# A change to a kernel

A Trainium2 kernel in Tile for eight cores. Each change is traced through the code before it is run; then its result is given, and at the end why.

## The inputs

From the reference program:

~~~python
kernel_name = 'mk_conv_preact_d1_conv_nchw256_e9570a'
_drawn_inputs = setup_float32
def setup_float32(seed: int = 0):
    np.random.seed(seed)
    _w = jnp.asarray
    def _rec_inputs():
        import jax
        import jax.numpy as jnp
        _gk = jax.random.key(0)
        x = -7.109e-05 + 0.9999 * jax.random.normal(jax.random.fold_in(_gk, 1), (16, 256, 128, 128), jnp.float32)
        return x
    x = _rec_inputs()
    def _L0_conv_setup():
        import jax, jax.numpy as jnp
        import numpy as np
        POS_IDX = np.array([0, 2, 4, 10, 14, 20, 22, 24])
        NEG_IDX = np.array([6, 7, 8, 11, 13, 16, 17, 18])
        def _build_rpdc_kernel(weight):
            C = weight.shape[0]
            w = weight.reshape(C, 1, 9)
            tap = w[:, :, 1:]
            buf = jnp.zeros((C, 1, 25), dtype=weight.dtype)
            buf = buf.at[:, :, POS_IDX].set(tap)
            buf = buf.at[:, :, NEG_IDX].set(-tap)
            return buf.reshape(C, 1, 5, 5)
        key = jax.random.key(0)
        kx, kw = jax.random.split(key)
        x = jax.random.normal(kx, (16, 256, 128, 128), dtype=jnp.float32)
        weight = jax.random.normal(kw, (256, 1, 3, 3), dtype=jnp.float32) * 0.1
        return {'x': x, 'weight': weight}
    _L0_conv_all = _L0_conv_setup()
    _L0_conv_in = {k: v for k, v in _L0_conv_all.items() if k in ('weight', )}
    del _L0_conv_all
    return {
        "x": x,
        "L0_conv_weight": _L0_conv_in["weight"],
    }
def setup_float32(seed=0):
    import zlib
    import numpy as np
    out = dict(_drawn_inputs(seed))
    spreads = {}
    factors = {}
    for name, (base, spread) in spreads.items():
        noise = np.random.default_rng([zlib.crc32(name.encode()), seed]).standard_normal(out[name].shape)
        drawn = base * np.exp(spread * noise) if base else spread * noise
        out[name] = jnp.asarray(drawn.astype(out[name].dtype))
    for name, factor in factors.items():
        out[name] = (out[name] * factor).astype(out[name].dtype)
    return out
def setup_inputs():
    return {k: jnp.asarray(v).astype(jnp.bfloat16) for k, v in setup_float32(0).items()}
~~~

## The kernel

This version passes the check below.

~~~python
import ml_dtypes
import numpy as np
import concourse.bass as bass
from concourse import mybir
from concourse.libnrt import ArmIdentity, get_dma_mask_from_physical, logical_to_physical_core_id
BF16 = mybir.dt.bfloat16
F32 = mybir.dt.float32
ALU = mybir.AluOpType
ACTF = mybir.ActivationFunctionType
N_CORES = 8
PHASES = 4
EXTRA0 = 29
OWN0 = 28
RANKS = ((4, 1, 5), (2, 6, 3, 7), (7,))
FIRST = (4, 0)
DEPTH = (5, 3, 3)
NX = 5
OWN = 5
IMAGE_STEPS = 2
EARLY = 3
NM = 11
PITCH = 66
BAND = NM * PITCH
SLOTS = [
    (None, None, 0, (4, 6, 1)),
    (None, None, 3, (5,)),
    (1, 0, 1, (6, 1)),
    (1, 0, 2, (7, 2)),
    (1, 0, 3, (8, 3)),
    (None, None, 2, (2, 7)),
    (0, 1, 1, (1, 6)),
    (0, 1, 2, (2, 7)),
    (0, 1, 3, (3, 8)),
    (None, None, 1, (4,)),
    (None, None, 4, (5, 8, 3)),
]
POS_IDX = [0, 2, 4, 10, 14, 20, 22, 24]
NEG_IDX = [6, 7, 8, 11, 13, 16, 17, 18]
TERM = {(1, i // 5 - 2, i % 5): t + 1 for t, i in enumerate(POS_IDX)}
TERM.update({(-1, i // 5 - 2, i % 5): t + 1 for t, i in enumerate(NEG_IDX)})
def _band_runs():
    left = set()
    for m, (ain, aout, dxi, taps) in enumerate(SLOTS):
        for t in taps:
            hits = [(sg, s) for s in (0, -1, 1) for sg in (1, -1)
                    if TERM.get((sg, 2 * s + (0 if ain is None else ain - aout), dxi)) == t]
            assert len(hits) == 1
            left.add((hits[0][0], m * PITCH + 1 - hits[0][1], t))
    assert len(left) == 22
    runs = []
    while left:
        best = None
        for a in sorted(left):
            for b in sorted(left):
                if b[0] == a[0] and b[1] > a[1] and b[2] > a[2]:
                    run, dc, dt = [a, b], b[1] - a[1], b[2] - a[2]
                    while (a[0], run[-1][1] + dc, run[-1][2] + dt) in left:
                        run.append((a[0], run[-1][1] + dc, run[-1][2] + dt))
                    if best is None or len(run) > len(best):
                        best = run
        best = best or [min(left)]
        two = len(best) > 1
        runs.append((best[0][0], best[0][1], best[1][1] - best[0][1] if two else 1,
                     best[0][2], best[1][2] - best[0][2] if two else 1, len(best)))
        left -= set(best)
    return runs
def input_shard_spec():
    return {}
def _credit_signals(ranks):
    table = [()] * 128
    for base in range(0, 128, 8):
        core = [logical_to_physical_core_id(base + r) for r in range(8)]
        table[core[0]] = tuple((core[r], r + 3 if r < 5 else r + 7) for r in ranks)
    return tuple(table)
CREDITS = tuple(_credit_signals(sorted(ranks)) for ranks in RANKS)
def _identity():
    return np.tile(np.eye(64, dtype=np.float32), (2, 1)).astype(ml_dtypes.bfloat16)
def kernel(tc, ins, outs):
    nc = tc.nc
    x, wt, out = ins["x"], ins["L0_conv_weight"], outs[0]
    xv = x.rearrange("b (g q c) (h a) w -> g b (c h) q (a w)", q=4, c=2, a=2)
    ov = out.rearrange("b c (h a) w -> b h c (a w)", a=2)
    from contextlib import ExitStack
    with ExitStack() as es:
        pool = lambda name, bufs, **kw: es.enter_context(tc.tile_pool(name=name, bufs=bufs, **kw))
        const = pool("const", 1)
        rpool = pool("recv", 1)
        wpool = pool("wpool", 2)
        wxpool = pool("wxpool", 1)
        xpool = pool("xpool", 1)
        npool = pool("npool", 1)
        spool = pool("spool", 3)
        small = pool("small", 4)
        dpool = pool("dpool", PHASES, space=bass.MemoryType.DRAM)
        pconv = pool("pconv", 3, space=bass.MemoryType.PSUM)
        pstat = pool("pstat", 1, space=bass.MemoryType.PSUM)
        wrev = const.tile([128, 4 * BAND], BF16, name="wrev")
        ident_d = nc.inline_tensor(_identity(), name="identity")
        ident = const.tile([128, 64], BF16, name="ident")
        wraw = const.tile([2, 32, 4, 9], BF16, name="wraw")
        def group_index(eng):
            pid = eng.partition_id()
            idx = (2 * pid + 3) % 7
            return pid, idx, idx + (OWN0 - 3) * (pid == 0)
        nc.scalar.dma_start(out=wraw[:].rearrange("c g q t -> c (g q) t"), in_=wt.rearrange("(j c) o kh kw -> c j (o kh kw)", c=2))
        nc.scalar.dma_start(out=ident[:], in_=ident_d[:, :])
        psp, isp, g0sp = group_index(nc.sync)
        eps = const.tile([128, 1], F32, name="eps")
        nc.vector.memset(eps[:], 1e-5)
        ones = const.tile([128, 128], F32, name="ones")
        nc.vector.memset(ones[:], 1.0 / 128.0)
        zeros = const.tile([128, 512], BF16, name="zeros")
        nc.vector.memset(zeros[:], 0.0)
        bands = [const.tile([2, 62 + 4 * BAND + 2], BF16, name=f"band{i}") for i in range(2)]
        nc.vector.memset(bands[0][:], 0.0)
        pdv, idv, g0dv = group_index(nc.vector)
        recv = [[rpool.tile([128, len(RANKS[t]), 2048], BF16, name=f"recv{t}_{d}") for d in range(DEPTH[t])] for t in range(len(RANKS))]
        xbuf = [xpool.tile([128, 2, 4, 256], BF16, name=f"xt{i}") for i in range(NX)]
        xn = []
        for i in range(2):
            t = npool.tile([128, 4, 2, 2, 132], BF16, name=f"xn{i}")
            nc.gpsimd.memset(t[:, :, :, :, 0:2], 0.0)
            nc.gpsimd.memset(t[:, :, :, :, 130:132], 0.0)
            xn.append(t)
        steps = []
        for ph in range(PHASES):
            for i in range(8):
                steps.append((ph, i))
                if ph and i % 3 == 1 and len(steps) > 10 and sum(j == PHASES for j, _ in steps) < 8:
                    steps.append((PHASES, sum(j == PHASES for j, _ in steps)))
        assert len(steps) == 40 and all(j == 0 for j, _ in steps[:8])
        def load(k, images=(0, 1), when=None):
            j, i = steps[k]
            xt = xbuf[k % NX]
            for b in images:
                if j == PHASES:
                    src, cond = xv[bass.ds(isp + (EXTRA0 - FIRST[0]), 1), 2 * i + b], has_extra
                elif j == 0:
                    src, cond = xv[bass.ds(g0sp, 1), 2 * i + b], when
                else:
                    src, cond = xv[bass.ds(isp + 7 * j, 1), 2 * i + b], not0
                src = src.rearrange("o p q e -> (o p) q e")
                for q in ((slice(0, 2), slice(2, 4)) if (k, b) == (0, 0) else (slice(0, 4),)):
                    for e in ((slice(0, 256),) if j == 0 else (slice(0, 128), slice(128, 256))):
                        nc.sync.dma_start(out=xt[:, b, q, e], in_=src[:, q, e], cond=cond)
        load(0)
        is0 = nc.sync.snap(psp == 0)
        not0 = nc.sync.snap(psp > 0)
        has_extra = nc.sync.snap((psp > 0) * (isp >= OWN0 - EXTRA0 + FIRST[0]))
        warm = const.tile([128, 1], F32, name="warm")
        nc.scalar.activation(out=warm[:], in_=eps[:], func=ACTF.Sqrt)
        runs = _band_runs()
        width = 62 + 4 * BAND + 2
        def fill_band(j, reverse=False):
            g = g0dv if j == 0 else idv + (7 * j if j < PHASES else EXTRA0 - FIRST[0])
            for sg, col, dc, tap, dt, n in runs:
                band = bands[int(reverse)][:]
                at, step = 62 + col, 1
                if reverse:
                    at, step = width - 1 - at, -1
                dst = bass.AP(tensor=band.tensor, offset=band.offset + at,
                              ap=[list(band.ap[0]), [2 * BAND * step, 2], [BAND * step, 2], [dc * step, n]])
                src = wraw[:, bass.ds(g, 1)].rearrange("c g (l p) t -> c p (g l) t", l=2)[:, :, :, tap:tap + (n - 1) * dt + 1:dt]
                nc.vector.tensor_scalar(out=dst, in0=src, scalar1=float(sg), scalar2=None, op0=ALU.mult)
        def weight_tile(j):
            return (wxpool.tile([128, 4, NM, PITCH], BF16, name="wx") if j == PHASES else
                    wpool.tile([128, 4, NM, PITCH], BF16, name="wm"))
        def spread_band(wtile, p):
            n = 2 * BAND
            for c in range(2):
                row = bands[0][c:c + 1, 0:n]
                src = bass.AP(tensor=row.tensor, offset=row.offset + 63 + p * n, ap=[list(row.ap[0]), [-1, 64], [1, n]])
                nc.sync.dma_start(out=wtile[64 * c:64 * c + 64, 2 * p:2 * p + 2].rearrange("p q m e -> p (q m e)"), in_=src)
        def copy_band():
            copy = dpool.tile([2, width], BF16, name="band_copy")
            nc.sync.dma_start(out=copy[:], in_=bands[1][:])
            return copy
        def spread_reversed(copy, cond, cs):
            for c in cs:
                row = copy[c:c + 1]
                src = bass.AP(tensor=row.tensor, offset=row.offset + 1, ap=[[1, 64], [1, 4 * BAND]])
                nc.sync.dma_start(out=wrev[64 * c:64 * c + 64, :], in_=src, cond=cond)
        def turn_band(wtile, p):
            r = wrev[:]
            src = bass.AP(tensor=r.tensor, offset=r.offset + 4 * BAND - 1 - p * BAND, ap=[list(r.ap[0]), [-1, BAND]])
            nc.vector.tensor_copy(wtile[:, p].rearrange("p m e -> p (m e)"), src)
        bst, mvs, scs = {}, {}, {}
        def stats_half(k, b, h):
            xt = xbuf[k % NX]
            if h == 0:
                bst[k, b] = small.tile([128, 2, 6], F32, name="st")
            nc.vector.bn_stats(out=bst[k, b][:, h, :], in_=xt[:, b, 2 * h:2 * h + 2, :].rearrange("p q e -> p (q e)"))
        def stats_aggregate(k, b):
            if b == 0:
                mvs[k] = small.tile([128, 2, 2], F32, name="mv")
            nc.vector.bn_aggr(out=mvs[k][:, b, :], in_=bst.pop((k, b))[:].rearrange("p h s -> p (h s)"))
        def stats_image(k, b):
            stats_half(k, b, 0)
            stats_half(k, b, 1)
            stats_aggregate(k, b)
        def stats_sum(k):
            mv = mvs[k]
            msq = small.tile([128, 2], F32, name="msq")
            nc.vector.tensor_tensor(out=msq[:], in0=mv[:, :, 0], in1=mv[:, :, 0], op=ALU.mult)
            nc.vector.tensor_tensor(out=mv[:, :, 1], in0=mv[:, :, 1], in1=msq[:], op=ALU.add)
            ps = pstat.tile([128, 2, 2], F32, name="ps_small")
            nc.tensor.matmul(ps[:].rearrange("p b s -> p (b s)"), ones[:], mv[:].rearrange("p b s -> p (b s)"), start=True, stop=True)
            return ps
        def stats_scale(k, ps):
            gs = small.tile([128, 2, 2], F32, name="gs")
            nc.vector.tensor_copy(gs[:].rearrange("p b s -> p (b s)"), ps[:].rearrange("p b s -> p (b s)"))
            sc = scs[k] = small.tile([128, 2, 2], F32, name="sc")
            nc.vector.tensor_tensor(out=sc[:, :, 0], in0=gs[:, :, 0], in1=gs[:, :, 0], op=ALU.mult)
            nc.vector.tensor_tensor(out=sc[:, :, 0], in0=gs[:, :, 1], in1=sc[:, :, 0], op=ALU.subtract)
            nc.scalar.activation(out=sc[:, :, 1], in_=sc[:, :, 0], func=ACTF.Sqrt, bias=eps[:, 0:1], scale=1.0)
            nc.vector.reciprocal(sc[:, :, 0], sc[:, :, 1])
            nc.vector.scalar_tensor_tensor(out=sc[:, :, 1], in0=gs[:, :, 0], scalar=-1.0, in1=sc[:, :, 0], op0=ALU.mult, op1=ALU.mult)
        def image_sum(k, b):
            mv = mvs[k][:, b]
            nc.vector.scalar_tensor_tensor(out=mv[:, 1:2], in0=mv[:, 0:1], scalar=mv[:, 0:1], in1=mv[:, 1:2], op0=ALU.mult, op1=ALU.add)
            ps = pstat.tile([128, 2], F32, name="ps_small")
            nc.tensor.matmul(ps[:], ones[:], mv, start=True, stop=True)
            return ps
        def image_scale(k, b, ps):
            if b == 0:
                scs[k] = small.tile([128, 2, 2], F32, name="sc")
            sc = scs[k][:, b]
            nc.vector.tensor_scalar(out=sc[:, 0:1], in0=ps[:, 0:1], scalar1=ps[:, 0:1], scalar2=ps[:, 1:2], op0=ALU.mult, op1=ALU.subtract)
            nc.scalar.activation(out=sc[:, 1:2], in_=sc[:, 0:1], func=ACTF.Sqrt, bias=eps[:, 0:1], scale=-1.0)
            nc.vector.reciprocal(sc[:, 0:1], sc[:, 1:2])
            nc.vector.tensor_scalar(out=sc[:, 1:2], in0=ps[:, 0:1], scalar1=sc[:, 0:1], scalar2=-1.0, op0=ALU.mult, op1=ALU.mult)
        def normalise(k, images=(0, 1), pieces=(slice(0, 4),)):
            xk, xt, sc = xn[k % 2], xbuf[k % NX], scs[k]
            for b in images:
                for q in pieces:
                    nc.vector.tensor_scalar(out=xk[:, q, b, :, 2:130], in0=xt[:, b, q].rearrange("p q (a w) -> p q a w", a=2),
                                            scalar1=sc[:, b, 0:1], scalar2=sc[:, b, 1:2], op0=ALU.mult, op1=ALU.add)
        def conv_mat(k, m, o, c, q, b, lane):
            P = slice(64 * c, 64 * c + 64)
            if m < 0:
                lhsT, rhs = ident[P, :], xbuf[k % NX][P, b, q, :].rearrange("p (a w) -> p a w", a=2)
            else:
                ain, aout, dxi, _ = SLOTS[m]
                lhsT, xk = weights[steps[k][0]][P, 2 * (q % 2) + q // 2, m, 0:64], xn[k % 2]
                if ain is None:
                    rhs = xk[P, q, b, :, dxi:dxi + 128]
                else:
                    o, rhs = o[:, aout, :], xk[P, q, b, ain, dxi:dxi + 128]
            nc.tensor.matmul(o, lhsT, rhs, start=(m == -1), stop=(m == NM - 1), tile_position=(64 * c, 64 * lane))
        def conv_pair(k, pc, hq):
            for q2 in range(2):
                for m in range(-1, NM):
                    for c in range(2):
                        for b in range(2):
                            conv_mat(k, m, pc[64 * b:64 * b + 64, c, q2], c, 2 * hq + q2, b, b)
        def conv_image(k, pc, hq, b, mats):
            for m in mats:
                for c in range(2):
                    for q2 in range(2):
                        conv_mat(k, m, pc[64 * q2:64 * q2 + 64, c, 0], c, hq + 2 * q2, b, q2)
        def evacuate(stage, hq, pc):
            nc.scalar.activation(out=stage[:, 2 * hq:2 * hq + 2].rearrange("p q c e -> p c q e"),
                                 in_=pc[:].rearrange("p c q a w -> p c q (a w)"), func=ACTF.Identity)
        def evacuate_image(stage, hq, b, pc):
            nc.scalar.activation(out=stage[:, 2 * b + hq], in_=pc[:, :, 0].rearrange("p c a w -> p c (a w)"), func=ACTF.Identity)
        count = [0, 0, 0]
        def back(k, stage):
            j, i = steps[k]
            jobs = []
            for half in ((0, 1) if k < IMAGE_STEPS else (None,)):
                for t in ((0, 2) if j == PHASES else (0, 1)):
                    if t == 2 and i < OWN:
                        continue
                    ranks = RANKS[t]
                    n = count[t] - (half == 1)
                    count[t] = n + 1
                    d = n % DEPTH[t]
                    slot = recv[t][d]
                    inc = None
                    if n >= DEPTH[t] and half != 1:
                        inc = cc.remote_sem_update_broadcast(credit[t][d], signals=CREDITS[t], release=[slot[:]]).ins.remote_sem_inc()
                    jobs.append((half, t, d, slot, inc, ranks, second[t][k] if half == 1 else arrived[t][d]))
            rows = lambda half: slice(0, 128) if half is None else slice(64 * half, 64 * half + 64)
            for arm in tc.SwitchCoreId([mybir.EngineType.Pool], n=128):
                r = arm.logical % 8
                base = arm.logical - r
                p0 = logical_to_physical_core_id(base)
                pa0 = ArmIdentity(p0, n=128).pa
                if k == 0 and r == 0:
                    cc.wait_entry_barrier(synchronizes=[])
                for half, t, d, slot, inc, ranks, sem in jobs:
                    if inc is not None:
                        cc.wait_inc(credit[t][d], inc, block_collective=True)
                    if r == 0:
                        tot = (1 if half is None else 4 if (k, half) == (0, 0) else 2) * sum(get_dma_mask_from_physical(logical_to_physical_core_id(base + o), p0).bit_count() for o in ranks)
                        cc.wait_inc(sem, tot, acquire=[slot[rows(half)]])
                    elif r in ranks:
                        s, mask = RANKS[t].index(r), get_dma_mask_from_physical(arm.pa.phys, p0)
                        flat = stage[:].rearrange("p q c e -> p (q c e)")
                        if half is None:
                            parts = [(slot[:, s], flat)]
                        else:
                            n = 512 if (k, half) == (0, 0) else 1024
                            parts = [(slot[rows(half), s, 1024 * l + e:1024 * l + e + n],
                                      flat[64 * l:64 * l + 64, 1024 * half + e:1024 * half + e + n])
                                     for e in range(0, 1024, n) for l in range(2)]
                        for dst, src in parts:
                            cc.remote_dma(dst, src, remote_sem=sem, pid=pa0.pnc, routing_id=pa0.rid, dma_engine_mask=mask)
            for half, t, d, slot, inc, ranks, sem in (sorted(jobs, key=lambda v: v[1]) if k == 1 else jobs):
                g = (EXTRA0, None, OWN0)[t] if j == PHASES else 7 * j + FIRST[t]
                imgs = range(2) if half is None else (half,)
                for b in imgs:
                    o = ov[2 * i + b]
                    if t == 0 and j == 0 and i < OWN and half is None:
                        nc.sync.dma_start(out=o[:, 8 * OWN0:8 * OWN0 + 8, :],
                                          in_=stage[64 * b:64 * b + 64].rearrange("p q c e -> p (q c) e"), cond=is0)
                    elif t == 0 and j == 0 and i < OWN:
                        for l in range(2):
                            nc.sync.dma_start(out=o[:, 8 * OWN0 + 4 * l:8 * OWN0 + 4 * l + 4, :],
                                              in_=stage[64 * l:64 * l + 64, 2 * b:2 * b + 2].rearrange("p q c e -> p (q c) e"), cond=is0)
                for b in imgs:
                    nc.sync.dma_start(out=ov[2 * i + b][:, 8 * g:8 * (g + len(ranks)), :],
                                      in_=slot[64 * b:64 * b + 64].rearrange("p s (c e) -> p (s c) e", c=8), cond=is0)
        cc = es.enter_context(tc.collective(replica_groups=[list(range(8))], shared_outs=[s[:] for ring in recv for s in ring],
                                            sems=2 * (sum(DEPTH) + IMAGE_STEPS) - DEPTH[2]))
        sems = list(cc.sems)
        arrived = [[sems.pop() for _ in range(n)] for n in DEPTH]
        second = [[sems.pop() for _ in range(IMAGE_STEPS)] for _ in range(2)]
        credit = [[sems.pop() for _ in range(n)] for n in DEPTH[:2]]
        def psum():
            return pconv.tile([128, 2, 2, 2, 128], F32, name="pc")
        es.enter_context(tc.manual_schedule())
        idle = pstat.tile([128, 512], F32, name="ps_idle")
        def keep_warm(n):
            for _ in range(n):
                nc.tensor.matmul(idle[:], zeros[:, 0:128], zeros[:], start=True, stop=True)
        halves = (slice(0, 4, 2), slice(1, 4, 2))
        weights = {0: weight_tile(0)}
        keep_warm(10)
        fill_band(0)
        spread_band(weights[0], 0)
        spread_band(weights[0], 1)
        for k in range(1, NX):
            load(k, when=None if k < EARLY else is0)
        nc.gpsimd.memset(bands[1][:], 0.0)
        nc.gpsimd.memset(wrev[:], 0.0)
        units = [(k, b) for k in range(IMAGE_STEPS) for b in range(2)]
        stats_image(0, 0)
        pcs = [psum(), psum()]
        for hq in range(2):
            conv_image(0, pcs[hq], hq, 0, [-1])
        ps = image_sum(0, 0)
        keep_warm(3)
        stats_half(0, 1, 0)
        image_scale(0, 0, ps)
        normalise(0, (0,), halves)
        for n, (k, b) in enumerate(units):
            after = units[n + 1:] + [(IMAGE_STEPS, 0), (IMAGE_STEPS, 1)]
            kn, bn = after[0]
            if b == 0:
                stage = spool.tile([128, 4, 2, 256], BF16, name="stage")
            stats_half(kn, bn, 1)
            stats_aggregate(kn, bn)
            if kn == IMAGE_STEPS:
                stats_image(kn, 1)
            pc = pcs[0] if n == 0 else psum()
            conv_image(k, pc, 0, b, range(0 if n == 0 else -1, NM))
            evacuate_image(stage, 0, b, pc)
            pc = pcs[1] if n == 0 else psum()
            first = range(0 if n == 0 else -1, 4)
            conv_image(k, pc, 1, b, first)
            if kn < IMAGE_STEPS:
                ps = image_sum(kn, bn)
                stats_half(*after[1], 0)
                image_scale(kn, bn, ps)
                normalise(kn, (bn,), halves)
            conv_image(k, pc, 1, b, range(first.stop, NM))
            evacuate_image(stage, 1, b, pc)
            if kn == IMAGE_STEPS:
                ps = stats_sum(kn)
                stats_scale(kn, ps)
                normalise(kn)
            if b == 1:
                back(k, stage)
                load(k + EARLY, when=not0)
        fills = {2: 1, 7: PHASES, 10: 2, 20: 3}
        turns = {5: (1, 0), 6: (1, 1), 7: (1, 2, 3), 10: (PHASES, 0, 1, 2, 3)}
        turns.update({10 * j - 7 + p: (j, p) for j in (2, 3) for p in range(4)})
        for k in range(IMAGE_STEPS, len(steps)):
            stage = spool.tile([128, 4, 2, 256], BF16, name="stage")
            if k + 1 < len(steps):
                stats_image(k + 1, 0)
                stats_image(k + 1, 1)
            pc = psum()
            conv_pair(k, pc, 0)
            evacuate(stage, 0, pc)
            if k + 1 < len(steps):
                ps = stats_sum(k + 1)
                stats_scale(k + 1, ps)
                normalise(k + 1)
            pc = psum()
            conv_pair(k, pc, 1)
            evacuate(stage, 1, pc)
            back(k, stage)
            if k + EARLY < len(steps):
                load(k + EARLY, when=not0)
            if k in turns:
                j, *ps = turns[k]
                if j not in weights:
                    weights[j] = weight_tile(j)
                for p in ps:
                    turn_band(weights[j], p)
            for c in range(2):
                if k - 1 - c in fills:
                    spread_reversed(copy, has_extra if fills[k - 1 - c] == PHASES else not0, (c,))
            if k in fills:
                fill_band(fills[k], reverse=True)
                copy = copy_band()
~~~

## The check

Each version is built for the chip and then run in the instruction-level simulator with its race detector on. The run must end, and the outputs must be finite and agree with the reference within bounds. A version can fail by a data race, a semaphore race, a deadlock, NaN or inf, wrong values, a read of memory that it has not written, or a refusal by the build. The simulator fills memory that was never written with NaN and refuses most reads of bytes that still belong to an earlier tile. Tile gives a tile its slot at its first write; tiles of one tag take their slots in the order in which the code first writes them, while other ready work may be reordered; a deadlock over slots is found when the kernel is built.

## Change 1, to the kernel above

~~~diff
--- before.py
+++ after.py
@@ -13,9 +13,9 @@
 OWN0 = 28
 RANKS = ((4, 1, 5), (2, 6, 3, 7), (7,))
 FIRST = (4, 0)
-DEPTH = (5, 3, 3)
+DEPTH = (5, 3, 4)
 NX = 5
-OWN = 5
+OWN = 4
 IMAGE_STEPS = 2
 EARLY = 3
 NM = 11
@@ -116,6 +116,7 @@
         pdv, idv, g0dv = group_index(nc.vector)
         recv = [[rpool.tile([128, len(RANKS[t]), 2048], BF16, name=f"recv{t}_{d}") for d in range(DEPTH[t])] for t in range(len(RANKS))]
         xbuf = [xpool.tile([128, 2, 4, 256], BF16, name=f"xt{i}") for i in range(NX)]
+        x0std = xpool.tile([128, 4, 256], BF16, name="x0std")
         xn = []
         for i in range(2):
             t = npool.tile([128, 4, 2, 2, 132], BF16, name=f"xn{i}")
@@ -184,6 +185,7 @@
             r = wrev[:]
             src = bass.AP(tensor=r.tensor, offset=r.offset + 4 * BAND - 1 - p * BAND, ap=[list(r.ap[0]), [-1, BAND]])
             nc.vector.tensor_copy(wtile[:, p].rearrange("p m e -> p (m e)"), src)
+        halves = (slice(0, 4, 2), slice(1, 4, 2))
         bst, mvs, scs = {}, {}, {}
         def stats_half(k, b, h):
             xt = xbuf[k % NX]
@@ -229,16 +231,29 @@
             nc.scalar.activation(out=sc[:, 1:2], in_=sc[:, 0:1], func=ACTF.Sqrt, bias=eps[:, 0:1], scale=-1.0)
             nc.vector.reciprocal(sc[:, 0:1], sc[:, 1:2])
             nc.vector.tensor_scalar(out=sc[:, 1:2], in0=ps[:, 0:1], scalar1=sc[:, 0:1], scalar2=-1.0, op0=ALU.mult, op1=ALU.mult)
+        def centre_image(ps):
+            sc = scs[0] = small.tile([128, 2, 2], F32, name="sc")
+            shape = lambda t, q: t[:, q].rearrange("p q (a w) -> p q a w", a=2)
+            x0 = xbuf[0][:, 0]
+            for n, q in enumerate(halves):
+                nc.vector.tensor_scalar(out=xn[0][:, q, 0, :, 2:130], in0=shape(x0, q), scalar1=ps[:, 0:1], scalar2=None, op0=ALU.subtract)
+                if n == 0:
+                    nc.vector.tensor_scalar(out=sc[:, 0, 0:1], in0=ps[:, 0:1], scalar1=ps[:, 0:1], scalar2=ps[:, 1:2], op0=ALU.mult, op1=ALU.subtract)
+                    nc.scalar.activation(out=sc[:, 0, 1:2], in_=sc[:, 0, 0:1], func=ACTF.Sqrt, bias=eps[:, 0:1], scale=-1.0)
+            for q in halves:
+                nc.vector.tensor_scalar(out=x0std[:, q], in0=x0[:, q], scalar1=sc[:, 0, 1:2], scalar2=None, op0=ALU.mult)
+            nc.vector.reciprocal(sc[:, 0, 0:1], sc[:, 0, 1:2])
         def normalise(k, images=(0, 1), pieces=(slice(0, 4),)):
             xk, xt, sc = xn[k % 2], xbuf[k % NX], scs[k]
             for b in images:
                 for q in pieces:
                     nc.vector.tensor_scalar(out=xk[:, q, b, :, 2:130], in0=xt[:, b, q].rearrange("p q (a w) -> p q a w", a=2),
                                             scalar1=sc[:, b, 0:1], scalar2=sc[:, b, 1:2], op0=ALU.mult, op1=ALU.add)
-        def conv_mat(k, m, o, c, q, b, lane):
+        def conv_mat(k, m, o, c, q, b, lane, ends=(-1, NM - 1)):
             P = slice(64 * c, 64 * c + 64)
             if m < 0:
-                lhsT, rhs = ident[P, :], xbuf[k % NX][P, b, q, :].rearrange("p (a w) -> p a w", a=2)
+                x0 = xbuf[k % NX][P, b, q, :] if ends[0] < 0 else x0std[P, q, :]
+                lhsT, rhs = ident[P, :], x0.rearrange("p (a w) -> p a w", a=2)
             else:
                 ain, aout, dxi, _ = SLOTS[m]
                 lhsT, xk = weights[steps[k][0]][P, 2 * (q % 2) + q // 2, m, 0:64], xn[k % 2]
@@ -246,23 +261,23 @@
                     rhs = xk[P, q, b, :, dxi:dxi + 128]
                 else:
                     o, rhs = o[:, aout, :], xk[P, q, b, ain, dxi:dxi + 128]
-            nc.tensor.matmul(o, lhsT, rhs, start=(m == -1), stop=(m == NM - 1), tile_position=(64 * c, 64 * lane))
+            nc.tensor.matmul(o, lhsT, rhs, start=(m == ends[0]), stop=(m == ends[1]), tile_position=(64 * c, 64 * lane))
         def conv_pair(k, pc, hq):
             for q2 in range(2):
                 for m in range(-1, NM):
                     for c in range(2):
                         for b in range(2):
                             conv_mat(k, m, pc[64 * b:64 * b + 64, c, q2], c, 2 * hq + q2, b, b)
-        def conv_image(k, pc, hq, b, mats):
+        def conv_image(k, pc, hq, b, mats, ends=(-1, NM - 1)):
             for m in mats:
                 for c in range(2):
                     for q2 in range(2):
-                        conv_mat(k, m, pc[64 * q2:64 * q2 + 64, c, 0], c, hq + 2 * q2, b, q2)
+                        conv_mat(k, m, pc[64 * q2:64 * q2 + 64, c, 0], c, hq + 2 * q2, b, q2, ends)
         def evacuate(stage, hq, pc):
             nc.scalar.activation(out=stage[:, 2 * hq:2 * hq + 2].rearrange("p q c e -> p c q e"),
                                  in_=pc[:].rearrange("p c q a w -> p c q (a w)"), func=ACTF.Identity)
-        def evacuate_image(stage, hq, b, pc):
-            nc.scalar.activation(out=stage[:, 2 * b + hq], in_=pc[:, :, 0].rearrange("p c a w -> p c (a w)"), func=ACTF.Identity)
+        def evacuate_image(stage, hq, b, pc, scale=1.0):
+            nc.scalar.activation(out=stage[:, 2 * b + hq], in_=pc[:, :, 0].rearrange("p c a w -> p c (a w)"), func=ACTF.Identity, scale=scale)
         count = [0, 0, 0]
         def back(k, stage):
             j, i = steps[k]
@@ -334,26 +349,21 @@
         def keep_warm(n):
             for _ in range(n):
                 nc.tensor.matmul(idle[:], zeros[:, 0:128], zeros[:], start=True, stop=True)
-        halves = (slice(0, 4, 2), slice(1, 4, 2))
         weights = {0: weight_tile(0)}
         keep_warm(10)
         fill_band(0)
         spread_band(weights[0], 0)
         spread_band(weights[0], 1)
-        for k in range(1, NX):
+        for k in range(1, OWN):
             load(k, when=None if k < EARLY else is0)
         nc.gpsimd.memset(bands[1][:], 0.0)
         nc.gpsimd.memset(wrev[:], 0.0)
         units = [(k, b) for k in range(IMAGE_STEPS) for b in range(2)]
         stats_image(0, 0)
-        pcs = [psum(), psum()]
-        for hq in range(2):
-            conv_image(0, pcs[hq], hq, 0, [-1])
         ps = image_sum(0, 0)
         keep_warm(3)
         stats_half(0, 1, 0)
-        image_scale(0, 0, ps)
-        normalise(0, (0,), halves)
+        centre_image(ps)
         for n, (k, b) in enumerate(units):
             after = units[n + 1:] + [(IMAGE_STEPS, 0), (IMAGE_STEPS, 1)]
             kn, bn = after[0]
@@ -363,19 +373,20 @@
             stats_aggregate(kn, bn)
             if kn == IMAGE_STEPS:
                 stats_image(kn, 1)
-            pc = pcs[0] if n == 0 else psum()
-            conv_image(k, pc, 0, b, range(0 if n == 0 else -1, NM))
-            evacuate_image(stage, 0, b, pc)
-            pc = pcs[1] if n == 0 else psum()
-            first = range(0 if n == 0 else -1, 4)
-            conv_image(k, pc, 1, b, first)
+            mats = list(range(NM)) + [-1] if n == 0 else list(range(-1, NM))
+            ends, scale = (mats[0], mats[-1]), scs[0][:, 0, 0:1] if n == 0 else 1.0
+            pc = psum()
+            conv_image(k, pc, 0, b, mats, ends)
+            evacuate_image(stage, 0, b, pc, scale)
+            pc = psum()
+            conv_image(k, pc, 1, b, mats[:5], ends)
             if kn < IMAGE_STEPS:
                 ps = image_sum(kn, bn)
                 stats_half(*after[1], 0)
                 image_scale(kn, bn, ps)
                 normalise(kn, (bn,), halves)
-            conv_image(k, pc, 1, b, range(first.stop, NM))
-            evacuate_image(stage, 1, b, pc)
+            conv_image(k, pc, 1, b, mats[5:], ends)
+            evacuate_image(stage, 1, b, pc, scale)
             if kn == IMAGE_STEPS:
                 ps = stats_sum(kn)
                 stats_scale(kn, ps)
~~~

### Trace

1. The hunks in order.
 - `DEPTH = (5, 3, 4)` and `OWN = 4`: recv2 gains a slot, the semaphore count moves, core 0 keeps group 28 for four steps.
 - `x0std`, [128, 4, 256] BF16 in xpool, new tag.
 - `halves` moves up, and `centre_image` is new: writes xn[0], sc, x0std.
 - `conv_mat` and `conv_image` take `ends`; `evacuate_image` takes `scale`.
 - Preload loop: `range(1, NX)` becomes `range(1, OWN)`.
 - The early residual matmuls into `pcs` go; unit 0 uses mats 0..10, then -1.

2. Semaphores. `sems=2 * (sum(DEPTH) + IMAGE_STEPS) - DEPTH[2]` gives 2·(12+2)−4 = 24. The pops are arrived 5+3+4 = 12, second 2·2 = 4, credit 5+3 = 8, which is 24. Table 2 is used when `j == PHASES` and `i >= OWN`, so i = 4..7: n = 0..3. `if n >= DEPTH[t]` never holds for t = 2, so `credit[2]`, which does not exist, is never indexed. Count closed.

3. Who supplies group 28? Core 7 has idx = (14+3)%7 = 3, and its extra load takes isp+25 = 28. It sends for i = 4..7 through `RANKS[2] = (7,)`. Core 0 stores group 28 itself for `j == 0 and i < OWN`, i = 0..3. Together they cover all eight steps once each; no rows are missing.

4. SBUF bytes per partition, since recv2 grows by 4096 and x0std by 2048.
 - const: wrev 5808, ident 128, wraw 2304, ones 512, zeros 1024, bands 2·5936 = 11872, eps and warm padded 64: 21712.
 - recv: 5·12288 + 3·16384 + 4·4096 = 126976.
 - weights: 3·5808 = 17424.
 - xpool: 5·4096 + 2048 = 22528. xn: 2·4224 = 8448. stage: 3·4096 = 12288.
 - small: (64+32+32+32+32)·4 = 768.
 
 The sum is 210144. The Trainium skill's SBUF page puts the usable space near 208 KiB, 212992 bytes, so about 2.8 KB remains. It appears to fit.

5. PSUM. `pc` is 2·2·2·128·4 = 4096 bytes, two banks, with c choosing the bank. Three buffers make 6 banks; ps_small and ps_idle make 8. Without `pcs`, unit 0 takes one tile per hq in order and each is evacuated. No extra bank is claimed.

6. Does the new accumulation order start properly? For n = 0, mats = [0..10, -1], ends = (0, -1). SLOTS[0] has `ain` None, so `start=(m == ends[0])` writes the whole [64, 2, 128] region, and the aout slices of m = 2, 3, 4 and 6, 7, 8 add afterwards. Each (c, q2) region lies in its own bank and partition half, so the start at q2 = 1 clears partitions 64..127 only; the PSUM page has the clear reach the bank on the quadrants written. Stop falls on m = -1. For n > 0, mats = [-1..10], `mats[:5]` is -1..3 and `mats[5:]` is 4..10, as formerly.

7. Arithmetic of `centre_image`. xn[0] image 0 becomes x − mean. sc[...,0] = mean² − E[x²] = −var, and Sqrt with scale −1 and bias eps gives std in sc[:, 0, 1:2]. x0std = x·std, then the reciprocal puts 1/std in sc[:, 0, 0:1]. PSUM holds conv(x − mean) + x·std; the evacuation scale 1/std yields conv(normalised) + x. The ones matmul makes the value equal on all partitions, so a per-partition scale is right for output lanes too. The [128, 1] fp32 scale is an operand ACTIVATE accepts. Padding columns are zero from the GpSimd memsets. `image_scale(0, 1)` writes only sc[:, 1]. x0std is written whole by the two halves before m = -1 reads it. Values close.

8. Preload loop. `range(1, OWN)` is k = 1, 2, 3. k = 1, 2 have `when=None`; k = 3 has is0. Later `load(k + EARLY, when=not0)` with k = 0 loads step 3 on the other cores, and with k = 1 loads step 4. Formerly k = 4 was also preloaded with is0. Question: what fills xbuf[4] on core 0 now?
 - `xt = xbuf[k % NX]` with k = 4 is xbuf[4], a separate tile written by nothing else.
 - Load 4: j = 0, cond = not0 = `psp > 0`, false on core 0.
 - The next load into xbuf[4] is step 9 (9 % 5 = 4). Steps 0..7 are phase 0; from step 8 on, j ≥ 1 takes not0 or has_extra, both false on core 0, since has_extra carries the factor (psp > 0).
 
 So on core 0 nothing ever writes xbuf[4].

9. Is it read there? The main loop has no core condition around compute. At k = 3, `stats_image(k + 1, 0)` runs `bn_stats` on `xbuf[4]` on every core, then `normalise(4)` and the identity matmul of step 4 read it too. The switch on core id in `back` covers only Pool work. For steps 5..8 core 0 reads stale but written data in xbuf[0..3], which is harmless. xbuf[4] alone is bare; with OWN = 5 = NX, every buffer had one load on core 0.

10. Does the result escape? On core 0 the step 4 stage is not stored, because `i < OWN` is 4 < 4, false, and core 0 is in no RANKS list. The NaN would stay in core 0's stats, xn[0], PSUM and stage, away from the outputs. xn[0] is overwritten by step 6 from xbuf[1], while its pads stay zero. The read itself nevertheless occurs, on every schedule.

11. Weighing. The space sum, semaphores, accumulation groups and algebra hold. The certain fault is the `bn_stats` on core 0 for step 4, which reads bytes no instruction has written; NaN on the way is the same event seen later. Forecast: the run is expected to fail at that read of never-written memory.

Verdict before the run: it reads memory that it has not written, or goes out of bounds (chance of passing: 12 in 100).

### Result

The version read memory that it had not written, or went out of bounds.

~~~text
concourse.bass_interp.WorkerFailure: Worker process crashed during simulation: 1 (exit code 1)
Worker 1 raised RuntimeError: Attempt to read data for sbuf tensor xt4_160 (id: 30) accessed memory that's uninitialized
~~~

## Trying a fix

Steps 8 and 9 found it: xt4 in "xt4_160" is xbuf[4], never filled on core 0. The message does not say which core worker 1 runs. The fault is the line `for k in range(1, OWN)`; the bound must cover all NX buffers, whatever OWN is.

~~~diff
--- before.py
+++ after.py
@@ -355,5 +355,5 @@
         spread_band(weights[0], 0)
         spread_band(weights[0], 1)
-        for k in range(1, OWN):
+        for k in range(1, NX):
             load(k, when=None if k < EARLY else is0)
         nc.gpsimd.memset(bands[1][:], 0.0)
~~~

With the bound at NX, `load(4, when=is0)` fills both images of xbuf[4] on core 0 and the later not0 load fills it elsewhere, as in the passing kernel. Core 0 then computes step 4 on written data and stores nothing of it, since OWN stays 4. No tile or semaphore is added. The remaining risk is a fault hidden in the new scaling of image 0 or in the fourth recv2 slot; both were traced as sound. Chance of passing: 90 in 100.

The patched version passed the check.

The pass confirms that filling `xbuf[4]` on core 0 was all the check lacked. The patch removes the read of never-written memory and takes back one line of the change: core 0 again loads step 4, whose result it discards. No stored output depends on that load, so the patch satisfies the check and does not mend an output that was wrong. "the bound must cover all NX buffers" is too strong, since a memset of `xbuf[4]` would also do. The patched version was not run on a chip.

## Why change 1 failed

A conditional load whose condition is false writes nothing, while compute without a core condition still reads the buffer on every core. Before the change the preload loop ran over `range(1, NX)`, so the preload gave core 0 one effective load of each buffer.

On a chip, by the code, only values that core 0 computes and discards would be spoiled: its step 4 is neither stored (`i < OWN` is false at i = 4) nor sent, since no `RANKS` entry holds 0. Core 0 reads `xbuf[4]` again at every fifth step from 9 to 39, and stores and sends nothing of those either. Pads of `xn[0]` and `xn[1]` stay untouched, and the matmul with `start` overwrites later PSUM. So only the checker objects.

The trace in hindsight. Steps 8 and 9 decided it, and step 10 rightly kept the bad data away from the outputs, though its list is short: step 9 and every tenth step after it bring the bad data into `xn[1]` as well. The total of step 4, 210144, is slightly low. It rounds the small tiles up to 32 bytes per partition but not `wrev`, the two bands and the three weight tiles, which take 16 bytes more each, so the total is 210240, and about 2,600 bytes remain of about 212,800. Its conclusion that the tiles fit holds. The result settles that the build accepted the space, since a simulator was running; the new accumulation order and the algebra are supported by the patched version, which passed with them.

To carry over. When a change shortens a conditional preload, list for each core which ring buffers still get a write whose condition is true there, and compare with the buffers that unconditional compute reads.
